# A change to a kernel

A Trainium2 kernel in raw Bass. Each change is traced through the code before it is run; then its result is given, and at the end why.

## The inputs

From the reference program:

~~~python
kernel_name = 'mk_seq_postln_d1_jaxref_r2_e5f0d8'
~~~

The reference program's inputs, by name, type and shape:

~~~text
L0_attn_x: float32 [2, 4096, 512]
L0_attn_h_filter: float32 [4, 512]
L0_attn_g_filter: float32 [4, 512]
L0_attn_h_synth: float32 [4, 512]
L0_attn_g_synth: float32 [4, 512]
L0_attn_norm_gamma: float32 [512]
L0_attn_norm_beta: float32 [512]
L0_ffn_w_gate: int32 [1536, 512]
L0_ffn_w_up: int32 [1536, 512]
L0_ffn_w_down: int32 [512, 1536]
~~~

## The kernel

This version passes the check below. Parts that the changes do not touch are left out, as marked.

~~~python
from contextlib import ExitStack
import concourse.bass as bass
from concourse import mybir
P = 128
BATCHES, SEQ, C = 2, 4096, 512
HID = 1536
NC = C // P
NH = HID // P
TOK = 1024
PER_BATCH = SEQ // TOK
ITERS = BATCHES * PER_BATCH
BLK = 512
SUBS = TOK // P
DSUB = BLK // P
M1 = TOK // 2
M2 = TOK // 4
XW = TOK + 6
LW = M1 + 2
QW = M2 + 3
HEAD = 32
LN_EPS = 1e-5
ATTN_EPS = 1e-6
X1_SCALE = 2048.0
H_SCALE = 0.125
WSCALE = 1.0 / 127.0
PIECES = 12
PW = HID
F32 = mybir.dt.float32
F16 = mybir.dt.float16
I32 = mybir.dt.int32
ALU = mybir.AluOpType
ACT = mybir.ActivationFunctionType
# ... lines 33 to 74 stand in the diff
        (THEN, "turn", 0), (THEN, "turn", 1), (THIS, "conv1", 3), (THIS, "out1", 3), (THEN, "turn", 2),
# ... lines 76 to 82 stand in the diff
                 [("synth1a", _c), ("synth1b", _c)]
FIRST_NORM = []
# ... lines 85 to 92 stand in the diff
              out):
    q_dram = nc.dram_tensor("q_scratch", [P, BATCHES, NC, SEQ // 4 + 3], F32, kind="Internal").ap()
    h2_dram = nc.dram_tensor("h2_scratch", [P, BATCHES, NC, SEQ // 4 + 3], F32, kind="Internal").ap()
    with ExitStack() as ctx:
        def sb(name, shape, dt=F32):
            return ctx.enter_context(nc.sbuf_tensor(name, shape, dt))
        def sem(name):
            return ctx.enter_context(nc.semaphore(name))
        w16 = sb("w16", [P, PIECES * PW], F16)
        coef = sb("coef", [P, NC, NCOEF])
        gamma_b = sb("gamma_b", [P, C])
        beta_b = sb("beta_b", [P, C])
        edge_sb = sb("edge_sb", [P, 2 * ITERS])
        ident = sb("ident", [P, P])
        mask = sb("mask", [P, P])
        zeros = sb("zeros", [P, 16])
        minus_half = sb("minus_half", [P, 1])
        eps1 = sb("eps1", [P, 1])
        xa = sb("xa", [P, NC, XW])
        l1 = sb("l1", [P, NC, LW])
        l2 = sb("l2", [P, NC, M2])
        h2 = sb("h2", [P, NC, M2])
        keys = sb("keys", [P, NC, M2])
        kv_sum = sb("kv_sum", [P, NC * P])
# ... lines 117 to 123 left out
        xb = sb("xb", [P, NC, XW])
# ... lines 125 to 127 left out
        h1 = h1_mem[:, :].rearrange("p (c n) -> p c n", c=NC)
# ... lines 129 to 132 left out
        s_chan = sb("s_chan", [P, NC, TOK])
        x1 = sb("x1", [P, SUBS, C])
        junk = sb("junk", [P, C], F16)
        st1 = sb("st1", [P, SUBS, 6])
        mv1 = sb("mv1", [P, SUBS, 2])
        rs1 = sb("rs1", [P, SUBS, 2])
        rs2 = sb("rs2", [P, SUBS, 6])
# ... lines 140 to 145 left out
        gate_s = sb("gate_s", [P, 2, BLK])
        h_f = sb("h_f", [P, 2, BLK])
        z = sb("z", [P, DSUB, C])
        rs3 = sb("rs3", [P, DSUB, 6])
        minus_part = sb("minus_part", [P, 1])
        ps_gu = [[ctx.enter_context(nc.psum_tensor(f"ps_{n}{k}", [P, BLK], F32)) for n in ("gate", "up")]
                 for k in range(2)]
        ps_d = [ctx.enter_context(nc.psum_tensor(f"ps_down{k}", [P, C], F32)) for k in range(2)]
        ps_x = ctx.enter_context(nc.psum_tensor("ps_x", [P, 512], F32))
        ps_y = ctx.enter_context(nc.psum_tensor("ps_y", [P, 512], F32))
        ld_const, zero_pads = sem("ld_const"), sem("zero_pads")
        ld_w = [sem(f"ld_w{n}") for n in range(3)]
        ld_xa = [sem(f"ld_xa{c}") for c in range(NC)]
        ld_xb, ld_q, ld_h2 = sem("ld_xb"), sem("ld_q"), sem("ld_h2")
        ld_xt = [sem(f"ld_xt{n}") for n in range(4)]
        st_q, st_h2 = sem("st_q"), sem("st_h2")
        st_out = [sem(f"st_out{t}") for t in range(DSUB)]
        set_dve, set_pool, coef_ready, w_cast = sem("set_dve"), sem("set_pool"), sem("coef_ready"), sem("w_cast")
        sums_zero = sem("sums_zero")
        l1_first, band2_first, low1_step, band2_step = (sem("l1_first"), sem("band2_first"), sem("low1_step"),
                                                        sem("band2_step"))
        exp_done, keys_step, turned, turn_out = sem("exp_done"), sem("keys_step"), sem("turned"), sem("turn_out")
        kv_ready, kv_added, blocks_step = sem("kv_ready"), sem("kv_added"), sem("blocks_step")
        diag_ready, conv1_ready, conv2_ready = sem("diag_ready"), sem("conv1_ready"), sem("conv2_ready")
# ... lines 170 to 176 stand in the diff
                                                           sem("var2"), sem("rstd2"), sem("shift2"))
        x1_ready, x1_turned, x1_hi_ready, x1_lo_ready = (sem("x1_ready"), sem("x1_turned"), sem("x1_hi_ready"),
                                                         sem("x1_lo_ready"))
        gu_ready, silu_done, h_mul, hi_done, lo_done = (sem("gu_ready"), sem("silu_done"), sem("h_mul"),
                                                        sem("hi_done"), sem("lo_done"))
        d_ready, z_done, nmean3, z_squares = sem("d_ready"), sem("z_done"), sem("nmean3"), sem("z_squares")
        var3, rstd3, shift3, out_done = sem("var3"), sem("rstd3"), sem("shift3"), sem("out_done")
        def hold(eng, semaphore, value):
            eng.wait_ge(semaphore, value)
            eng.nop(nofuse=True)
        def before(steps):
            def run(names, index, batch):
                for name, n in names:
                    if name in steps:
                        steps[name](index, batch, n)
            return run
        def diag(n):
            return z[:, n // 4, (n % 4) * P:(n % 4 + 1) * P]
        def before_analyses(eng, steps):
            def analysis(a, batch=0):
                for which, name, n in OPEN:
                    if name not in steps:
                        continue
                    if which is THIS:
                        steps[name](a, batch, n)
                    elif not first(a):
                        steps[name](a - 1, 0, n)
            analysis(0)
            analysis(1)
# ... lines 206 to 214 stand in the diff
            body(2, 0, True, True)
            body(3, 0, False, True)
            with eng.Fori(PER_BATCH, ITERS - 1) as i:
                body(i, 1, False, False)
            body(ITERS - 1, 1, False, True)
        def beside(b, k, i, batch, analysis, last, steps):
            for which, name, n in BESIDE.get((b, k), []):
                if name not in steps:
                    continue
                if which is NOW:
# ... lines 225 to 232 stand in the diff
            def load_xa(a, c):
                sp.dma_start(xa[:, c, :], x_chan[:, bass.ds(a, 1), c, :]).then_inc(ld_xa[c], 16)
            def low1(a, batch, p):
                if isinstance(a, int) and a == ITERS - 1:
                    return
                hold(sp, low1_step, (2 * a + p) * N_LOW1 + 6)
                load_xa(a + 1, 2 * p)
                load_xa(a + 1, 2 * p + 1)
            def keys_store(a, batch, _):
                at = (a - PER_BATCH * batch) * M2 + 1
                hold(sp, band2_step, (a + 1) * NC * N_BAND2)
                sp.dma_start(h2_dram[:, batch, :, bass.ds(at, M2)], h2[:, :, :]).then_inc(st_h2, 16)
                hold(sp, keys_step, (a + 1) * N_KEYS)
                sp.dma_start(q_dram[:, batch, :, bass.ds(at, M2)], keys[:, :, :]).then_inc(st_q, 16)
            def load_xb(j):
                sp.dma_start(xb[:, :, :], x_chan[:, bass.ds(j, 1), :, :].rearrange("p a c n -> p (a c) n")
                             ).then_inc(ld_xb, 16)
            def load_bands(j, batch):
                at = (j - PER_BATCH * batch) * M2
                hold(sp, st_q, 16 * PER_BATCH * (batch + 1))
                hold(sp, st_h2, 16 * PER_BATCH * (batch + 1))
                sp.dma_start(q_in[:, :, :], q_dram[:, batch, :, bass.ds(at, QW)]).then_inc(ld_q, 16)
                sp.dma_start(h2_in[:, :, :], h2_dram[:, batch, :, bass.ds(at, QW)]).then_inc(ld_h2, 16)
            def load_xt(j, t):
                sp.dma_start(xt[:, t % 4, :], x_tok[bass.ds(j * TOK + t * P, P), :]).then_inc(ld_xt[t % 4], 16)
            def after_norm2(j, batch, t):
                if isinstance(j, int) and j == ITERS - 1 and t >= 4:
                    return
                hold(sp, r_ready, SUBS * j + t + 1)
                load_xt(j + (t + 4) // SUBS, (t + 4) % SUBS)
            def load_weights(a, batch, _):
                if isinstance(a, int) and a == PER_BATCH:
                    return
                for n in range(3):
                    if not first(a):
                        hold(sp, w_cast, 3 * a)
                    sp.dma_start(stage[:, n * PW:(n + 1) * PW], weights[:, bass.ds((a * 3 + n) * PW, PW)]
                                 ).then_inc(ld_w[n], 16)
            def out1(a, batch, c):
                if c == 3:
                    low1(a, batch, 1)
            def first_bands(a, batch, _):
                if isinstance(a, int) and a == PER_BATCH - 1:
                    hold(sp, zero_pads, 64)
# ... lines 277 to 283 stand in the diff
            for dst, src in ((coef[:, :, 0:16], taps), (edge_sb[:, :], edge), (ident[:, :], identity),
                             (mask[:, :], block_mask), (head_of[:, :, :], head_mask),
                             (spread[:, :, :], head_spread), (gamma_b[:, :], gamma), (beta_b[:, :], beta)):
                sp.dma_start(dst, src).then_inc(ld_const, 16)
            hold(sp, set_dve, 1)
            for dram in (q_dram, h2_dram):
                for at, width in ((0, 1), (SEQ // 4 + 1, 2)):
                    sp.dma_start(dram[:, :, :, at:at + width], zeros[:, 0:8 * width].rearrange(
                        "p (b c w) -> p b c w", b=BATCHES, c=NC), allow_slow_non_contiguous=True
                        ).then_inc(zero_pads, 16)
            load_xb(0)
            before_analyses(sp, {**steps, "out1": out1, "weights": load_weights, "kv": first_bands})
            run(FIRST_NORM, 0, 0)
            def body(i, batch, analysis, last):
                more = not (last and batch == 1)
# ... lines 299 to 307 stand in the diff
                            B = 2 * i + b
                            hold(sp, out_done, DSUB * B + t + 1)
                            sp.dma_start(out[bass.ds(B * BLK + t * P, P), :], z[:, t, :]).then_inc(st_out[t], 16)
            iterations(sp, body)
            for t in range(DSUB):
                hold(sp, st_out[t], 16 * (2 * ITERS + 1))
        @block.tensor
# ... lines 315 to 329 stand in the diff
                    mm = pe.transpose(bank[:, n * P:(n + 1) * P], src, ident[:, :])
                mm.then_inc(turned, 1)
            def kv(a, batch, _):
                pe.wait_ge(turn_out, NC * (a + 1))
                for c in range(NC):
                    for n in range(2):
                        mm = pe.matmul(ps_x[:, c * P:(c + 1) * P], kvt[:, c, n * P:(n + 1) * P],
                                       kvt[:, c, (2 + n) * P:(3 + n) * P], start=(n == 0), stop=(n == 1))
                mm.then_inc(kv_ready, 1)
# ... lines 339 to 346 stand in the diff
                    mm = pe.matmul(ps_y[0:HEADS, 0:QW], z_heads[:, c, :], q_in[:, c, :], start=(c == 0),
                                   stop=(c == NC - 1))
                mm.then_inc(den_ready, 1)
# ... lines 350 to 357 stand in the diff
                    pe.wait_ge(att_done, NC * j + c)
                pe.matmul(ps_y[:, 0:QW], spread[:, c, :], den[:, :], start=True, stop=True)
                pe.matmul(ps_x[:, 0:QW], kv_blocks[:, c, :], q_in[:, c, :], start=True, stop=True
# ... lines 361 to 372 stand in the diff
            def norm3(j, batch, t):
                s = SUBS * j + t
                pe.wait_ge(x1_ready, s + 1)
                if t == 0:
# ... lines 377 to 384 stand in the diff
            steps = {"turn": turn, "kv": kv, "dens": dens, "attend": attend, "norm1": norm1, "norm3": norm3}
            def gate_up(B, b, k):
                if k == 0:
                    pe.wait_ge(x1_hi_ready, DSUB * (B + 1))
                    pe.wait_ge(x1_lo_ready, DSUB * (B + 1))
                pe.wait_ge(h_mul, NH * B + k + 1)
                for g in range(2):
                    for c in range(NC):
                        w = w16[:, (g * NC + c) * PW + k * P:(g * NC + c) * PW + (k + 1) * P]
                        pe.matmul(ps_gu[k % 2][g][:, :], w, x1_hi[:, b, c, :], start=(c == 0), stop=False)
                        mm = pe.matmul(ps_gu[k % 2][g][:, :], w, x1_lo[:, b, c, :], start=False, stop=(c == NC - 1))
                mm.then_inc(gu_ready, 1)
            def down(B, t):
                pe.wait_ge(z_done, DSUB * B + t + 1)
                for k in range(NH):
                    if t == 0 and k >= NH - 3:
                        pe.wait_ge(hi_done, NH * B + k + 1)
                        pe.wait_ge(lo_done, NH * B + k + 1)
                    elif t == 0 and k == 0:
                        pe.wait_ge(hi_done, NH * B + NH - 3)
                        pe.wait_ge(lo_done, NH * B + NH - 3)
                    w = w16[:, 2 * NC * PW + k * C:2 * NC * PW + (k + 1) * C]
                    pe.matmul(ps_d[t % 2][:, :], h_hi[:, k, t * P:(t + 1) * P], w, start=(k == 0), stop=False)
                    mm = pe.matmul(ps_d[t % 2][:, :], h_lo[:, k, t * P:(t + 1) * P], w, start=False,
                                   stop=(k == NH - 1))
                mm.then_inc(d_ready, 1)
            def body(i, batch, analysis, last):
                for b in range(2):
                    for k in range(NH):
                        gate_up(2 * i + b, b, k)
                        beside(b, k, i, batch, analysis, last, steps)
                    for t in range(DSUB):
                        beside(b, NH + t, i, batch, analysis, last, steps)
# ... lines 418 to 427 left out
            def conv2(a, batch, c):
                pe.wait_ge(low1_step, (2 * a + 2) * N_LOW1)
# ... lines 430 to 436 left out
            before_analyses(pe, {**steps, "conv1": conv1, "conv2": conv2})
            run = before(steps)
            run(FIRST_MIX + FIRST_NORM, 0, 0)
            pe.wait_ge(w_cast, PIECES)
            iterations(pe, body)
        @block.scalar
        def _(act):
            def first_tap(dst, src, c, tap, done):
                nc.scalar.activation(dst, src, ACT.Copy, scale=coef[:, c, tap:tap + 1]).then_inc(done, 1)
            def low1(a, batch, p):
                for c in (2 * p, 2 * p + 1):
                    act.wait_ge(ld_xa[c], 16 * (a + 1))
                    if c == 0 and not first(a):
                        act.wait_ge(band2_step, NC * N_BAND2 * a)
                    first_tap(l1[:, c, :], xa[:, c, 0:2 * LW - 1:2], c, H0, l1_first)
            def band2(a, batch, c):
                act.wait_ge(low1_step, (2 * a + c // 2 + 1) * N_LOW1)
                if c == 0 and not first(a):
                    act.wait_ge(keys_step, N_KEYS * a)
                    act.wait_ge(turned, NC * a)
                    act.wait_ge(st_h2, 16 * a)
                first_tap(l2[:, c, :], l1[:, c, 0:2 * M2 - 1:2], c, H0, band2_first)
                first_tap(h2[:, c, :], l1[:, c, 0:2 * M2 - 1:2], c, G0, band2_first)
            def exp(a, batch, _):
                act.wait_ge(band2_step, NC * N_BAND2 * (a + 1))
                nc.scalar.activation(keys[:, :, :], keys[:, :, :], ACT.Exp).then_inc(exp_done, 1)
# ... lines 463 to 470 stand in the diff
            def high1(j, batch, p):
# ... lines 472 to 481 stand in the diff
            def synth2(j, batch, c):
# ... lines 483 to 489 stand in the diff
            def attend(j, batch, c):
                act.wait_ge(qk_ready, NC * j + c + 1)
                if not (isinstance(j, int) and NC * j + c < 2):
                    act.wait_ge(syn2_step, N_SYN2 * (NC * j + c - 1))
                nc.scalar.activation(att[:, c % 2, :], ps_y[:, 0:QW], ACT.Copy).then_inc(rden_out, 1)
            def normq(j, batch, t):
                act.wait_ge(nmean2, SUBS * j + t + 1)
                nc.scalar.activation(junk[:, :], x1[:, t, :], ACT.Square, bias=rs2[:, t, 1:2],
                                     accum_out=rs2[:, t, 2:3]).then_inc(r_squares, 1)
            def normx(j, batch, t):
                act.wait_ge(shift2, SUBS * j + t + 1)
                act.wait_ge(r_squares, SUBS * j + t + 1)
                nc.scalar.activation(x1[:, t, :], x1[:, t, :], ACT.Identity, bias=rs2[:, t, 5:6],
                                     scale=rs2[:, t, 4:5]).then_inc(x1_ready, 1)
            def norm3(j, batch, t):
                act.wait_ge(x1_turned, SUBS * j + t + 1)
                nc.scalar.activation(x1_hi[:, t // DSUB, :, (t % DSUB) * P:(t % DSUB + 1) * P],
                                     ps_y[:, :].rearrange("p (c n) -> p c n", c=NC), ACT.Copy
                                     ).then_inc(x1_hi_ready, 1)
            early = {"low1": low1, "band2": band2, "high1": high1, "attend": attend, "synth2": synth2,
                     "norm3": norm3}
            late = {"exp": exp, "turn": turn, "normq": normq, "normx": normx}
            def out1(a, batch, c):
                half = LW // 2
                act.wait_ge(conv1_ready, 2 * a + c - 1)
                nc.scalar.activation(l1[:, c, 0:half], ps_gu[c - 2][0][:, 0:half], ACT.Copy)
                nc.scalar.activation(l1[:, c, half:LW], ps_gu[c - 2][1][:, 0:half], ACT.Copy
                                     ).then_inc(l1_first, 1)
            def out2(a, batch, c):
                act.wait_ge(conv2_ready, 2 * a + c - 1)
                for g, band in enumerate((l2, h2)):
                    nc.scalar.activation(band[:, c, :], ps_d[c - 2][:, g * M2:(g + 1) * M2], ACT.Copy
                                         ).then_inc(band2_first, 1)
            def cast_weights(a, batch, _):
                if isinstance(a, int) and a == PER_BATCH:
                    return
                for n in range(3):
                    act.wait_ge(ld_w[n], 16 * (a + 1))
                    nc.scalar.activation(w16[:, bass.ds((a * 3 + n) * PW, PW)], stage[:, n * PW:(n + 1) * PW],
                                         ACT.Copy).then_inc(w_cast, 1)
            act.wait_ge(coef_ready, 6)
            before_analyses(act, {**early, **late, "out1": out1, "out2": out2, "cast": cast_weights})
            run = before({**early, **late})
            run(FIRST_MIX + FIRST_NORM, 0, 0)
            def normalise(B, t):
                act.wait_ge(shift3, DSUB * B + t + 1)
                nc.scalar.activation(z[:, t, :], z[:, t, :], ACT.Identity, bias=rs3[:, t, 5:6],
                                     scale=rs3[:, t, 4:5]).then_inc(out_done, 1)
            def body(i, batch, analysis, last):
                for b in range(2):
                    B = 2 * i + b
                    for k in range(NH):
# ... lines 542 to 544 left out
                        beside(b, k, i, batch, analysis, last, early)
                        act.wait_ge(h_mul, NH * B + k + 3)
                        nc.scalar.activation(h_hi[:, k, :], h_f[:, k % 2, :], ACT.Copy).then_inc(hi_done, 1)
                        beside(b, k, i, batch, analysis, last, late)
                    for t in range(DSUB):
                        beside(b, NH + t, i, batch, analysis, last, early)
                        if t > 0:
                            normalise(B, t - 1)
                        beside(b, NH + t, i, batch, analysis, last, late)
# ... lines 554 to 559 left out
        def _(pool):
# ... lines 561 to 569 left out
            def norm1(j, batch, t):
                s = SUBS * j + t
# ... lines 572 to 580 left out
            def norm1_and_x(j, batch, t):
                xbeta(j, batch, t)
                norm1(j, batch, t)
            def norm2(j, batch, t):
                pool.wait_ge(r_ready, SUBS * j + t + 1)
                nc.gpsimd.tensor_tensor(rs2[:, t, 1:2], rs2[:, t, 0:1], minus_part[:, :], ALU.mult
                                        ).then_inc(nmean2, 1)
            def scale_and_shift(rs, n, squares, eps, shrink, var, rstd, shift):
                hold(pool, squares, n)
# ... lines 590 to 595 left out
            def normq(j, batch, t):
                scale_and_shift(rs2[:, t, :], SUBS * j + t + 1, r_squares, LN_EPS, X1_SCALE ** -2,
                                var2, rstd2, shift2)
            steps = {"norm1": norm1_and_x, "norm2": norm2, "normq": normq}
            before(steps)(FIRST_NORM, 0, 0)
            def body(i, batch, analysis, last):
                for b in range(2):
                    for k in range(NH + DSUB):
                        beside(b, k, i, batch, analysis, last, steps)
# ... lines 605 to 614 left out
        def _(dve):
# ... lines 616 to 620 left out
            for dst, a, b in ((S12, S0 + 1, S0 + 2), (S01, S0, S0 + 1), (S23, S0 + 2, S0 + 3),
                              (T12, T0 + 1, T0 + 2), (T01, T0, T0 + 1), (T23, T0 + 2, T0 + 3)):
# ... lines 623 to 627 left out
            def tap(acc, src, c, n, add=None):
                return V.scalar_tensor_tensor(out=acc, in0=src, scalar=coef[:, c, n:n + 1],
                                              in1=acc if add is None else add, op0=ALU.mult, op1=ALU.add)
# ... lines 631 to 633 left out
            def pair_taps(dst, src, p, g, j, first_done, step, base):
                for k in range(1, 4):
                    for u in range(2):
# ... lines 637 to 641 left out
                        tap(dst[:, c, :], src[:, c, k:k + 2 * LW - 1:2], c, g + k).then_inc(step, 1)
# ... lines 643 to 645 left out
            def low1(a, batch, p):
                pair_taps(l1, xa, p, H0, a, l1_first, low1_step, (2 * a + p) * N_LOW1)
            def band2(a, batch, c):
                n = (NC * a + c) * N_BAND2
                dve.wait_ge(low1_step, (2 * a + c // 2 + 1) * N_LOW1)
                dve.wait_ge(band2_first, 2 * (NC * a + c + 1))
                for k in range(1, 4):
                    for which, (band, g) in enumerate(((l2, H0), (h2, G0))):
                        if k > 1:
                            dve.wait_ge(band2_step, n + 2 * (k - 1) + which - 1)
                        tap(band[:, c, :], l1[:, c, k:k + 2 * M2 - 1:2], c, g + k).then_inc(band2_step, 1)
                dve.wait_ge(band2_step, n + 5)
                if c == 0 and not first(a):
                    dve.wait_ge(turned, NC * a)
                    dve.wait_ge(st_q, 16 * a)
                V.tensor_scalar(keys[:, c, :], l2[:, c, :], 0.0, None, ALU.min).then_inc(band2_step, 1)
            def keys_sum(a, batch, _):
                dve.wait_ge(exp_done, a + 1)
                for c in range(NC):
                    V.scalar_tensor_tensor(out=keys[:, c, :], in0=l2[:, c, :], scalar=0.0, in1=keys[:, c, :],
                                           op0=ALU.max, op1=ALU.add, accum_out=z_part[:, c:c + 1]
                                           ).then_inc(keys_step, 1)
                dve.wait_ge(keys_step, N_KEYS * a + NC)
                V.tensor_tensor(z_sum[:, :], z_sum[:, :], z_part[:, :], ALU.add).then_inc(keys_step, 1)
            def kv(a, batch, _):
                dve.wait_ge(kv_ready, a + 1)
                V.tensor_tensor(kv_sum[:, :], ps_x[:, :], kv_sum[:, :], ALU.add).then_inc(kv_added, 1)
            def blocks(a, batch, _):
                dve.wait_ge(kv_added, PER_BATCH * (batch + 1))
                V.tensor_tensor(kv_blocks[:, :, :], kv_sum[:, :].rearrange("p (c n) -> p c n", c=NC),
                                mask[:, None, :].to_broadcast([P, NC, P]), ALU.mult).then_inc(blocks_step, 1)
                dve.wait_ge(keys_step, N_KEYS * PER_BATCH * (batch + 1))
# ... lines 678 to 680 left out
            def high1(j, batch, p):
                pair_taps(h1, xb, p, G0, j, h1_first, high1_step, (2 * j + p) * N_HIGH1)
            def dens(j, batch, _):
# ... lines 684 to 687 left out
            def attend(j, batch, c):
                dve.wait_ge(rden_out, NC * j + c + 1)
                V.tensor_tensor(att[:, c % 2, :], ps_x[:, 0:QW], att[:, c % 2, :], ALU.mult).then_inc(att_done, 1)
            def synth2(j, batch, c):
                n = (NC * j + c) * N_SYN2
                u = M2 + 1
                a_, h_ = att[:, c % 2, :], h2_in[:, c, :]
                odd, even = low[:, c % 2, 0:2 * u - 1:2], low[:, c % 2, 1:2 * u:2]
                dve.wait_ge(low_first, 2 * (NC * j + c + 1))
                tap(even, h_[:, 1:1 + u], c, T12).then_inc(syn2_step, 1)
                tap(odd, h_[:, 1:1 + u], c, T23).then_inc(syn2_step, 1)
                dve.wait_ge(syn2_step, n + 1)
                tap(even, h_[:, 2:2 + u], c, T0 + 3).then_inc(syn2_step, 1)
                dve.wait_ge(att_done, NC * j + c + 1)
                dve.wait_ge(syn2_step, n + 2)
                tap(odd, a_[:, 0:u], c, S01).then_inc(syn2_step, 1)
                dve.wait_ge(syn2_step, n + 3)
                tap(even, a_[:, 0:u], c, S0).then_inc(syn2_step, 1)
                dve.wait_ge(syn2_step, n + 4)
                tap(odd, a_[:, 1:1 + u], c, S23).then_inc(syn2_step, 1)
                dve.wait_ge(syn2_step, n + 5)
                tap(even, a_[:, 1:1 + u], c, S12).then_inc(syn2_step, 1)
                dve.wait_ge(syn2_step, n + 7)
                tap(even, a_[:, 2:2 + u], c, S0 + 3).then_inc(syn2_step, 1)
# ... lines 712 to 745 stand in the diff
            def norm1(j, batch, t):
                s = SUBS * j + t
                dve.wait_ge(s_ready, s + 1)
                V.bn_stats(st1[:, t, :], ps_x[:, :]).then_inc(s_stats, 1)
                aggregate(mv1[:, t, :], st1[:, t, :], s_stats, s + 1).then_inc(s_mv, 1)
                dve.wait_ge(s_mv, s + 1)
                V.scalar_tensor_tensor(out=x1[:, t, :], in0=ps_x[:, :], scalar=mv1[:, t, 0:1],
                                       in1=gamma_b[:, :], op0=ALU.subtract, op1=ALU.mult).then_inc(s_centred, 1)
            def norm2(j, batch, t):
                s = SUBS * j + t
                dve.wait_ge(s_centred, s + 1)
                dve.wait_ge(x_beta, s + 1)
                dve.wait_ge(rstd1, s + 1)
                V.scalar_tensor_tensor(out=x1[:, t, :], in0=x1[:, t, :], scalar=rs1[:, t, 1:2],
                                       in1=xt[:, t % 4, :], op0=ALU.mult, op1=ALU.add,
                                       accum_out=rs2[:, t, 0:1]).then_inc(r_ready, 1)
            def norm3(j, batch, t):
                dve.wait_ge(x1_hi_ready, SUBS * j + t + 1)
                cols = slice((t % DSUB) * P, (t % DSUB + 1) * P)
                V.tensor_tensor(x1_lo[:, t // DSUB, :, cols], ps_y[:, :].rearrange("p (c n) -> p c n", c=NC),
                                x1_hi[:, t // DSUB, :, cols], ALU.subtract).then_inc(x1_lo_ready, 1)
            steps = {"low1": low1, "band2": band2, "keys": keys_sum, "kv": kv, "blocks": blocks, "high1": high1,
                     "dens": dens, "attend": attend, "synth2": synth2, "synth1a": synth1a, "synth1b": synth1b,
                     "norm1": norm1, "norm2": norm2, "norm3": norm3}
            def out1(a, batch, c):
                dve.wait_ge(l1_first, NC * a + c + 1)
                edges(l1[:, c, :], a).then_inc(low1_step, N_LOW1 // 2)
            def out2(a, batch, c):
                dve.wait_ge(band2_first, 2 * (NC * a + c + 1))
                V.tensor_scalar(keys[:, c, :], l2[:, c, :], 0.0, None, ALU.min).then_inc(band2_step, N_BAND2)
            def kv_add(a, batch, _):
                kv(a, batch, 0)
                if isinstance(a, int) and a == PER_BATCH - 1:
                    blocks(a, batch, 0)
                    dve.wait_ge(blocks_step, N_BLOCKS)
# ... lines 781 to 783 left out
            before_analyses(dve, {**{name: steps[name] for name in steps if name != "kv"}, "out1": out1,
                                  "out2": out2, "kv_add": kv_add})
            run = before(steps)
            run(FIRST_MIX + FIRST_NORM, 0, 0)
            def body(i, batch, analysis, last):
                for b in range(2):
                    B = 2 * i + b
                    for k in range(NH):
# ... lines 792 to 796 left out
                        beside(b, k, i, batch, analysis, last, steps)
# ... lines 798 to 800 left out
                    for t in range(DSUB):
                        n = DSUB * B + t
                        beside(b, NH + t, i, batch, analysis, last, steps)
# ... lines 804 to 810 left out
def kernel(L0_attn_x, L0_attn_h_filter, L0_attn_g_filter, L0_attn_h_synth, L0_attn_g_synth,
# ... lines 812 to 818 left out
    x_chan = np.stack([padded[:, j // PER_BATCH, :, j % PER_BATCH * TOK:j % PER_BATCH * TOK + XW]
# ... lines 820 to 830 left out
    edge[:, 0::PER_BATCH, 0] = 0.0
    edge[:, PER_BATCH - 1::PER_BATCH, 1] = 0.0
# ... lines 833 to 849 left out
~~~

## The check

Each version is built for the chip and then run in the instruction-level simulator with its race detector on. The run must end, and the outputs must be finite and agree with the reference within bounds. A version can fail by a data race, a semaphore race, a deadlock, NaN or inf, wrong values, a read of memory that it has not written, or a refusal by the build. The simulator fills memory that was never written with NaN and refuses most reads of bytes that still belong to an earlier tile.

## Change 1, to the kernel above

~~~diff
--- before.py
+++ after.py
@@ -33,42 +33,40 @@
 H0, G0, S0, T0 = 0, 4, 8, 12
 S12, S01, S23, T12, T01, T23 = 16, 17, 18, 19, 20, 21
 NCOEF = 22
-NEXT, NOW, ANA = "next iteration", "this iteration", "analysis"
+NEXT, NOW, ANA, LATE = "next iteration", "this iteration", "analysis", "close of the former analysis"
 BESIDE = {
-    (0, 0): [(NOW, "norm2", 4), (NOW, "normq", 4), (NOW, "norm1", 6)],
-    (0, 1): [(NOW, "normx", 4), (NOW, "norm2", 5), (NOW, "normq", 5), (NOW, "norm1", 7),
-             (ANA, "low1", 0)],
-    (0, 2): [(NOW, "norm3", 4), (NOW, "normx", 5), (NOW, "norm2", 6), (NOW, "normq", 6)],
-    (0, 3): [(NOW, "norm3", 5), (NOW, "normx", 6), (NOW, "norm2", 7), (NOW, "normq", 7),
-             (ANA, "low1", 1)],
-    (0, 4): [(NOW, "norm3", 6), (NOW, "normx", 7), (NEXT, "high1", 0)],
-    (0, 5): [(NOW, "norm3", 7)],
-    (0, 6): [(NEXT, "dens", 0)],
-    (0, 7): [(NEXT, "high1", 1)],
-    (0, 8): [(NEXT, "attend", 0), (NEXT, "synth2", 0)],
-    (0, 9): [(NEXT, "synth1a", 0)],
-    (0, 11): [(NEXT, "synth1b", 0)],
-    (0, 12): [(NEXT, "attend", 1), (NEXT, "synth2", 1)],
-    (0, 13): [(NEXT, "synth1a", 1)],
-    (0, 14): [(NEXT, "synth1b", 1)],
-    (0, 15): [(NEXT, "attend", 2), (NEXT, "synth2", 2)],
-    (1, 0): [(NEXT, "synth1a", 2)],
-    (1, 1): [(NEXT, "synth1b", 2)],
-    (1, 2): [(NEXT, "attend", 3), (NEXT, "synth2", 3)],
-    (1, 3): [(NEXT, "synth1a", 3)],
-    (1, 5): [(NEXT, "synth1b", 3), (ANA, "band2", 0)],
-    (1, 6): [(ANA, "band2", 1)],
-    (1, 7): [(NEXT, "norm1", 0), (ANA, "band2", 2)],
-    (1, 8): [(NEXT, "norm2", 0), (NEXT, "normq", 0), (NEXT, "norm1", 1), (ANA, "band2", 3), (ANA, "exp", 0)],
-    (1, 9): [(NEXT, "normx", 0), (NEXT, "norm2", 1), (NEXT, "normq", 1), (NEXT, "norm1", 2)],
-    (1, 10): [(NEXT, "norm3", 0), (NEXT, "normx", 1), (NEXT, "norm2", 2), (NEXT, "normq", 2),
-              (NEXT, "norm1", 3), (ANA, "keys", 0)],
-    (1, 11): [(NEXT, "norm3", 1), (NEXT, "normx", 2), (NEXT, "norm2", 3), (NEXT, "normq", 3)],
-    (1, 12): [(NEXT, "norm3", 2), (NEXT, "normx", 3), (ANA, "turn", 0), (ANA, "turn", 1), (ANA, "turn", 2),
-              (ANA, "turn", 3)],
-    (1, 13): [(ANA, "kv", 0), (NEXT, "norm3", 3), (ANA, "blocks", 0)],
-    (1, 14): [(NEXT, "norm1", 4)],
-    (1, 15): [(NEXT, "norm1", 5)],
+    (0, 0): [(NOW, "norm1", 4), (LATE, "keys", 0)],
+    (0, 1): [(NOW, "norm2", 4), (NOW, "normq", 4), (NOW, "norm1", 5)],
+    (0, 2): [(NOW, "normx", 4), (NOW, "norm2", 5), (NOW, "normq", 5), (ANA, "low1", 0)],
+    (0, 3): [(NOW, "norm3", 4), (NOW, "normx", 5), (NOW, "norm1", 6)],
+    (0, 4): [(NOW, "norm3", 5), (NOW, "norm2", 6), (NOW, "normq", 6), (NOW, "norm1", 7)],
+    (0, 5): [(NOW, "normx", 6), (NOW, "norm2", 7), (NOW, "normq", 7), (ANA, "low1", 1)],
+    (0, 6): [(NOW, "norm3", 6), (NOW, "normx", 7), (LATE, "turn", 0), (NEXT, "bands", 0)],
+    (0, 7): [(NOW, "norm3", 7), (LATE, "turn", 2)],
+    (0, 8): [(LATE, "turn", 1), (LATE, "turn", 3), (LATE, "kv", 0)],
+    (0, 9): [(LATE, "blocks", 0), (NEXT, "high1", 0)],
+    (0, 10): [(NEXT, "dens", 0)],
+    (0, 11): [(NEXT, "high1", 1)],
+    (0, 12): [(NEXT, "attend", 0), (NEXT, "synth1a", 0)],
+    (0, 13): [(NEXT, "synth2", 0), (NEXT, "synth1a", 1)],
+    (0, 14): [(NEXT, "attend", 1), (NEXT, "synth1a", 2)],
+    (0, 15): [(NEXT, "synth2", 1), (NEXT, "synth1a", 3)],
+    (1, 0): [(NEXT, "synth1b", 0)],
+    (1, 1): [(NEXT, "attend", 2)],
+    (1, 2): [(NEXT, "synth2", 2)],
+    (1, 3): [(NEXT, "synth1b", 1)],
+    (1, 4): [(NEXT, "attend", 3)],
+    (1, 5): [(NEXT, "synth2", 3)],
+    (1, 6): [(NEXT, "synth1b", 2)],
+    (1, 8): [(NEXT, "synth1b", 3)],
+    (1, 9): [(NEXT, "norm1", 0)],
+    (1, 10): [(NEXT, "norm2", 0), (NEXT, "normq", 0), (NEXT, "norm1", 1)],
+    (1, 11): [(NEXT, "normx", 0), (NEXT, "norm2", 1), (NEXT, "normq", 1), (NEXT, "norm1", 2)],
+    (1, 12): [(NEXT, "norm3", 0), (NEXT, "normx", 1), (NEXT, "norm2", 2), (NEXT, "normq", 2),
+              (NEXT, "norm1", 3), (ANA, "band2", 0)],
+    (1, 13): [(NEXT, "norm3", 1), (NEXT, "normx", 2), (NEXT, "norm2", 3), (NEXT, "normq", 3), (ANA, "band2", 1)],
+    (1, 14): [(NEXT, "norm3", 2), (NEXT, "normx", 3), (ANA, "band2", 2)],
+    (1, 15): [(NEXT, "norm3", 3), (ANA, "band2", 3), (ANA, "exp", 0)],
 }
 THEN, THIS = "former analysis", "this analysis"
 OPEN = [(THEN, "keys", 0), (THIS, "low1", 0), (THIS, "weights", 0), (THIS, "conv1", 2), (THIS, "out1", 2),
@@ -76,7 +74,6 @@
         (THEN, "turn", 3), (THIS, "band2", 0), (THIS, "band2", 1), (THIS, "conv2", 2), (THIS, "cast", 0),
         (THEN, "kv", 0), (THIS, "conv2", 3), (THEN, "kv_add", 0), (THIS, "out2", 2), (THIS, "out2", 3),
         (THIS, "exp", 0)]
-CLOSE = [(name, n) for which, name, n in OPEN if which is THEN]
 FIRST_MIX = [("high1", 0), ("dens", 0), ("high1", 1), ("attend", 0)]
 for _c in range(NC):
     FIRST_MIX += [("synth2", _c)] + ([("attend", _c + 1)] if _c + 1 < NC else []) + \
@@ -85,8 +82,8 @@
 for _s in range(7):
     FIRST_NORM += ([("norm3", _s - 3)] if 0 <= _s - 3 < 4 else []) + ([("normx", _s - 2)] if 0 <= _s - 2 < 4 else []) + \
                   ([("norm2", _s - 1), ("normq", _s - 1)] if 0 <= _s - 1 < 4 else []) + \
-                  ([("norm1", _s)] if _s < 6 else [])
-N_HIGH1, N_LOW1, N_BAND2, N_SYN2, N_SYN1, N_KEYS, N_BLOCKS = 8, 8, 7, 9, 10, 5, 5
+                  ([("norm1", _s)] if _s < 4 else [])
+N_HIGH1, N_LOW1, N_BAND2, N_SYN2, N_SYN1A, N_SYN1B, N_KEYS, N_BLOCKS = 8, 8, 7, 9, 5, 5, 5, 5
 AHEAD = PER_BATCH + 1
 HEADS = C // HEAD
 def mixer_ffn(nc, x_tok, x_chan, taps, gamma, beta, edge, weights, identity, block_mask, head_mask, head_spread,
@@ -170,7 +167,7 @@
         h1_first, low_first, high1_step = sem("h1_first"), sem("low_first"), sem("high1_step")
         den_ready, den_step, qk_ready, rden_out, att_done = (sem("den_ready"), sem("den_step"), sem("qk_ready"),
                                                              sem("rden_out"), sem("att_done"))
-        syn2_step, syn1_step = sem("syn2_step"), sem("syn1_step")
+        syn2_step, syn1a_step, syn1b_step = sem("syn2_step"), sem("syn1a_step"), sem("syn1b_step")
         s_ready, s_stats, s_mv, s_centred = sem("s_ready"), sem("s_stats"), sem("s_mv"), sem("s_centred")
         var1_eps, rstd1, x_beta = sem("var1_eps"), sem("rstd1"), sem("x_beta")
         r_ready, nmean2, r_squares, var2, rstd2, shift2 = (sem("r_ready"), sem("nmean2"), sem("r_squares"),
@@ -206,9 +203,10 @@
             with eng.Fori(2, PER_BATCH) as a:
                 analysis(a)
             analysis(PER_BATCH, 1)
-            before(steps)(CLOSE, PER_BATCH, 1)
         def first(index):
             return isinstance(index, int) and index == 0
+        def closed_before(j, batch):
+            return batch == 0 or (isinstance(j, int) and j == PER_BATCH)
         def iterations(eng, body):
             with eng.Fori(0, 2) as i:
                 body(i, 0, True, False)
@@ -225,8 +223,10 @@
                     steps[name](i, batch, n)
                 elif which is NEXT and not (last and batch == 1):
                     steps[name](i + 1, batch + (1 if last and not analysis else 0), n)
-                elif which is ANA and analysis and (name != "blocks" or last):
+                elif which is ANA and analysis:
                     steps[name](i + AHEAD, 1, n)
+                elif which is LATE and batch == 0 and (name != "blocks" or not analysis):
+                    steps[name](i + PER_BATCH, 1, n)
         block = ctx.enter_context(nc.Block())
         @block.sync
         def _(sp):
@@ -277,7 +277,10 @@
                     load_bands(0, 0)
                     for t in range(4):
                         load_xt(0, t)
-            steps = {"low1": low1, "keys": keys_store, "norm2": after_norm2}
+            def next_bands(j, batch, _):
+                hold(sp, syn2_step, N_SYN2 * NC * j)
+                load_bands(j, batch)
+            steps = {"low1": low1, "keys": keys_store, "norm2": after_norm2, "bands": next_bands}
             run = before(steps)
             for c in range(NC):
                 load_xa(0, c)
@@ -299,9 +302,8 @@
                 for b in range(2):
                     for k in range(NH + DSUB):
                         if (b, k) == (0, 0) and more:
-                            hold(sp, syn1_step, N_SYN1 * NC * (i + 1))
+                            hold(sp, syn1a_step, N_SYN1A * NC * (i + 1))
                             load_xb(i + 1)
-                            load_bands(i + 1, batch + (1 if last and not analysis else 0))
                         beside(b, k, i, batch, analysis, last, steps)
                         if k >= NH:
                             t = k - NH
@@ -315,15 +317,14 @@
         def _(pe):
             def turn(a, batch, c):
                 bank = (ps_x, ps_y)[c % 2]
-                beside_mix = batch == 1 and not (isinstance(a, int) and a == PER_BATCH)
                 if c == 0:
                     pe.wait_ge(keys_step, (a + 1) * N_KEYS - 1)
-                    if not first(a):
+                    if batch == 1:
+                        pe.wait_ge(s_centred, SUBS * (a - PER_BATCH + 1))
+                    elif not first(a):
                         pe.wait_ge(kv_added, a)
-                    if beside_mix:
-                        pe.wait_ge(s_centred, SUBS * (a - PER_BATCH) + 4)
-                if c == 1 and beside_mix:
-                    pe.wait_ge(x1_lo_ready, SUBS * (a - PER_BATCH) + 3)
+                if c == 1 and batch == 1:
+                    pe.wait_ge(x1_lo_ready, SUBS * (a - PER_BATCH + 1))
                 if c >= 2:
                     pe.wait_ge(turn_out, NC * a + c - 1)
                 for n, src in enumerate((keys[:, c, 0:P], keys[:, c, P:2 * P], l2[:, c, 0:P], l2[:, c, P:2 * P])):
@@ -339,8 +340,8 @@
             def dens(j, batch, _):
                 pe.wait_ge(ld_q, 16 * (j + 1))
                 pe.wait_ge(blocks_step, N_BLOCKS * (batch + 1))
-                if first(j):
-                    pe.wait_ge(turn_out, NC * AHEAD)
+                if closed_before(j, batch):
+                    pe.wait_ge(turn_out, NC * (j + PER_BATCH))
                 else:
                     pe.wait_ge(x1_lo_ready, SUBS * j)
                 for c in range(NC):
@@ -350,8 +351,8 @@
             def attend(j, batch, c):
                 if c == 0:
                     pe.wait_ge(den_step, 2 * (j + 1))
-                    if first(j):
-                        pe.wait_ge(kv_added, AHEAD)
+                    if closed_before(j, batch):
+                        pe.wait_ge(kv_added, j + PER_BATCH)
                     else:
                         pe.wait_ge(s_centred, SUBS * j)
                 else:
@@ -361,12 +362,10 @@
                           ).then_inc(qk_ready, 1)
             def norm1(j, batch, t):
                 if t == 0:
-                    pe.wait_ge(syn1_step, N_SYN1 * NC * (j + 1))
+                    pe.wait_ge(syn1b_step, N_SYN1B * NC * (j + 1))
                     pe.wait_ge(att_done, NC * (j + 1))
                 else:
                     pe.wait_ge(s_centred, SUBS * j + t)
-                if t == 4 and batch == 0:
-                    pe.wait_ge(kv_added, j + AHEAD)
                 for c in range(NC):
                     mm = pe.transpose(ps_x[:, c * P:(c + 1) * P], s_chan[:, c, t * P:(t + 1) * P], ident[:, :])
                 mm.then_inc(s_ready, 1)
@@ -377,8 +376,6 @@
                     pe.wait_ge(att_done, NC * (j + 1))
                 else:
                     pe.wait_ge(x1_lo_ready, s)
-                if t == 3 and batch == 0:
-                    pe.wait_ge(turn_out, NC * (j + AHEAD))
                 for c in range(NC):
                     mm = pe.transpose(ps_y[:, c * P:(c + 1) * P], x1[:, t, c * P:(c + 1) * P], ident[:, :])
                 mm.then_inc(x1_turned, 1)
@@ -463,8 +460,8 @@
             def turn(a, batch, c):
                 act.wait_ge(turned, NC * a + c + 1)
                 if c == 0:
-                    if batch == 1 and not (isinstance(a, int) and a == PER_BATCH):
-                        act.wait_ge(syn1_step, N_SYN1 * NC * (a - PER_BATCH + 1))
+                    if batch == 1:
+                        act.wait_ge(syn1a_step, N_SYN1A * NC * (a - PER_BATCH + 1))
                     if not first(a):
                         act.wait_ge(kv_ready, a)
                 nc.scalar.activation(kvt[:, c, :], (ps_x, ps_y)[c % 2][:, :], ACT.Copy).then_inc(turn_out, 1)
@@ -472,10 +469,8 @@
                 if p == 0:
                     act.wait_ge(ld_xb, 16 * (j + 1))
                     if not first(j):
-                        act.wait_ge(syn1_step, N_SYN1 * NC * j)
-                    if first(j):
-                        act.wait_ge(kv_ready, AHEAD)
-                    elif batch == 0 or isinstance(j, int):
+                        act.wait_ge(syn1a_step, N_SYN1A * NC * j)
+                    if closed_before(j, batch):
                         act.wait_ge(kv_ready, j + PER_BATCH)
                 for c in (2 * p, 2 * p + 1):
                     first_tap(h1[:, c, :], xb[:, c, 0:2 * LW - 1:2], c, G0, h1_first)
@@ -483,7 +478,7 @@
                 if c == 0:
                     act.wait_ge(ld_h2, 16 * (j + 1))
                 if not (isinstance(j, int) and NC * j + c < 2):
-                    act.wait_ge(syn1_step, N_SYN1 * (NC * j + c - 1))
+                    act.wait_ge(syn1b_step, N_SYN1B * (NC * j + c - 1))
                 u = M2 + 1
                 first_tap(low[:, c % 2, 0:2 * u - 1:2], h2_in[:, c, 0:u], c, T01, low_first)
                 first_tap(low[:, c % 2, 1:2 * u:2], h2_in[:, c, 0:u], c, T0, low_first)
@@ -712,34 +707,34 @@
                 dve.wait_ge(syn2_step, n + 8)
                 edges(low[:, c % 2, :], j).then_inc(syn2_step, 1)
             def synth1a(j, batch, c):
-                n = (NC * j + c) * N_SYN1
+                n = (NC * j + c) * N_SYN1A
                 even, odd = s_chan[:, c, 0:TOK - 1:2], s_chan[:, c, 1:TOK:2]
                 dve.wait_ge(high1_step, (2 * j + c // 2 + 1) * N_HIGH1)
                 if c == 0 and not first(j):
                     dve.wait_ge(s_ready, SUBS * j)
-                tap(even, h1[:, c, 0:M1], c, T0, xb[:, c, 3:3 + TOK - 1:2]).then_inc(syn1_step, 1)
-                tap(odd, h1[:, c, 1:1 + M1], c, T01, xb[:, c, 4:4 + TOK - 1:2]).then_inc(syn1_step, 1)
-                dve.wait_ge(syn1_step, n + 1)
-                tap(even, h1[:, c, 1:1 + M1], c, T12).then_inc(syn1_step, 1)
-                dve.wait_ge(syn1_step, n + 2)
-                tap(odd, h1[:, c, 2:2 + M1], c, T23).then_inc(syn1_step, 1)
-                dve.wait_ge(syn1_step, n + 3)
-                tap(even, h1[:, c, 2:2 + M1], c, T0 + 3).then_inc(syn1_step, 1)
+                tap(even, h1[:, c, 0:M1], c, T0, xb[:, c, 3:3 + TOK - 1:2]).then_inc(syn1a_step, 1)
+                tap(odd, h1[:, c, 1:1 + M1], c, T01, xb[:, c, 4:4 + TOK - 1:2]).then_inc(syn1a_step, 1)
+                dve.wait_ge(syn1a_step, n + 1)
+                tap(even, h1[:, c, 1:1 + M1], c, T12).then_inc(syn1a_step, 1)
+                dve.wait_ge(syn1a_step, n + 2)
+                tap(odd, h1[:, c, 2:2 + M1], c, T23).then_inc(syn1a_step, 1)
+                dve.wait_ge(syn1a_step, n + 3)
+                tap(even, h1[:, c, 2:2 + M1], c, T0 + 3).then_inc(syn1a_step, 1)
             def synth1b(j, batch, c):
-                n = (NC * j + c) * N_SYN1
+                n = (NC * j + c) * N_SYN1B
                 even, odd = s_chan[:, c, 0:TOK - 1:2], s_chan[:, c, 1:TOK:2]
                 lw = low[:, c % 2, :]
                 dve.wait_ge(syn2_step, (NC * j + c + 1) * N_SYN2)
-                dve.wait_ge(syn1_step, n + 4)
-                tap(odd, lw[:, 1:1 + M1], c, S01).then_inc(syn1_step, 1)
-                dve.wait_ge(syn1_step, n + 5)
-                tap(even, lw[:, 0:M1], c, S0).then_inc(syn1_step, 1)
-                dve.wait_ge(syn1_step, n + 6)
-                tap(odd, lw[:, 2:2 + M1], c, S23).then_inc(syn1_step, 1)
-                dve.wait_ge(syn1_step, n + 7)
-                tap(even, lw[:, 1:1 + M1], c, S12).then_inc(syn1_step, 1)
-                dve.wait_ge(syn1_step, n + 9)
-                tap(even, lw[:, 2:2 + M1], c, S0 + 3).then_inc(syn1_step, 1)
+                dve.wait_ge(syn1a_step, (NC * j + c) * N_SYN1A + 4)
+                tap(odd, lw[:, 1:1 + M1], c, S01).then_inc(syn1b_step, 1)
+                dve.wait_ge(syn1a_step, (NC * j + c + 1) * N_SYN1A)
+                tap(even, lw[:, 0:M1], c, S0).then_inc(syn1b_step, 1)
+                dve.wait_ge(syn1b_step, n + 1)
+                tap(odd, lw[:, 2:2 + M1], c, S23).then_inc(syn1b_step, 1)
+                dve.wait_ge(syn1b_step, n + 2)
+                tap(even, lw[:, 1:1 + M1], c, S12).then_inc(syn1b_step, 1)
+                dve.wait_ge(syn1b_step, n + 4)
+                tap(even, lw[:, 2:2 + M1], c, S0 + 3).then_inc(syn1b_step, 1)
             def aggregate(dst, src, stats, value):
                 hold(dve, stats, value)
                 return V.bn_aggr(dst, src)
~~~

### Trace

1. The hunks, in the diff's order.
 - `BESIDE` is rewritten: a kind `LATE` is added, former-analysis steps move to b=0 of the next iteration, a `bands` step appears, and `synth1a`/`synth1b` are placed apart.
 - `CLOSE` is removed. `FIRST_NORM` now covers norm1 for t<4. `N_SYN1` splits into `N_SYN1A` and `N_SYN1B`, both 5.
 - Semaphore `syn1_step` splits into `syn1a_step` and `syn1b_step`.
 - `before(steps)(CLOSE, PER_BATCH, 1)` goes, and `closed_before` is new.
 - `beside`: `LATE` runs when batch == 0, with index i+4. `blocks` runs only when `not analysis`.
 - sync: `next_bands` waits on `syn2_step`, and the load of `xb` waits on `syn1a_step`.
 - PE: waits of `turn`, `dens`, `attend`, `norm1`, `norm3` (banks ps_x, ps_y).
 - ACT: waits of `turn`, `high1`, `synth2`.
 - DVE: `synth1a` and `synth1b` counts.

2. Which analyses run. `before_analyses` runs a=0..4, with closing steps for a-1, so 0..3 are closed. Iterations are i=0,1 (batch 0, analysis True), i=2 (0, True, last True), i=3 (0, False, True), i=4..6 (batch 1), and i=7. ANA runs at i=0,1,2 with a=i+5=5,6,7. LATE runs at i=0..3 with a=4..7. Thus 4 is opened by `before_analyses` and closed at i=0, and 7 is opened at i=2 and closed at i=3. `blocks` runs at i=3 only, and its wait is kv_added >= 8. The counts close.

3. Bands for NEXT. The batch argument is `batch + (1 if last and not analysis else 0)`: i=3 gives j=4, batch 1. At i=2, last and analysis are both True, so batch is 0 and j=3. `load_bands(4,1)` waits st_q >= 128, that is the stores of a=0..7. On sync at i=3, `LATE keys` (a=7) sits at (0,0), before `bands` at (0,6). The order closes.

4. Does the `keys_store` wait for `band2_step` (a+1)*28 suit a=4 at i=0 (0,0)? band2 of a=4 comes from `before_analyses`, whose `out2` gives `N_BAND2` for two chunks and band2 14 for the others. Yes. The `exp` for a=4 is in `OPEN` as THIS. `keys_sum` on DVE waits exp_done >= 5, which is issued.

5. Sync order at i=0: at (0,0), `hold(syn1a_step, 20*(i+1))`, which the first mix supplies (`FIRST_MIX` holds synth1a for j=0). Then xb(1) is loaded. Readers of xb are high1 (ACT and DVE) and synth1a. synth1a of each c waits high1_step, and the last synth1a increments follow all taps. The first two taps read xb, with 5 increments per c, so 20 is reached only when all are done. This closes.
 The `bands` hold is syn2_step >= 36*j with j=i+1, so 36 at i=0: synth2 of j=0 done. q_in readers are PE `dens` and `attend` of j-1. synth2's wait on att_done for c=3 implies attend c=3 is done, and PE completes matmuls in program order. h2_in readers: ACT `low_first`, waited by synth2, and the taps of DVE synth2 itself. This closes.

6. sync `low1` in BESIDE, at (0,2) and (0,5): `hold(low1_step, (2a+p)*8+6)`. DVE low1 sits in the same slots, and ACT `early` too. The sync queue order at (0,6) `bands` has nothing ahead needing later work. `after_norm2` at (0,1),(0,2),(0,4),(0,5) holds r_ready, from DVE norm2 in the same slots. For t=4 it loads xt(j+1,0) into slot 0. norm2 t=4 reads slot 0, done by r_ready. The pool's xbeta writes xt at norm1 t. Does norm1 t=4 at (0,0) find xt 4 loaded? It was issued by after_norm2 t=0 at (1,10) or in FIRST_NORM. Fine.

7. `FIRST_NORM` now has norm1 t=0..3, normx to 3, norm3 to 3. BESIDE: norm1 0..3 at NEXT and 4..7 at NOW; norm2 4 at (0,1) follows norm1 4. normx 4 is at (0,2), norm3 4 at (0,3). norm1 6 waits s_centred >= 8i+6, from norm1 5 in the earlier slot (0,1). In (0,4) norm2 6 precedes norm1 7; norm1 6 was at (0,3). The chain closes.

8. PE `turn` at i=0, a=4, batch 1: turn 0 at (0,6) waits s_centred >= 8*(4-4+1)=8, norm1 t=7 of j=0 at (0,4). turn 2 at (0,7) writes ps_x and waits turn_out >= 4a+c-1.

   Order is now turn 0, turn 2, turn 1, turn 3. The waits are counts: turn c=2 waits turn_out >= 4a+1: turn 0 evacuated. It is right since the first turn in order is 0. turn c=1 waits x1_lo_ready >= 8, no turn_out wait; norm3 7 at (0,7) is in the same slot list before turn 2, so reachable. turn c=3 uses ps_y and waits turn_out >= 4a+2. In the order 0,2,1,3, the second increment is turn 2's, not turn 1's. Whether turn 1 has left ps_y is a matter for the ACT waits.

9. ACT `turn`: `act.wait_ge(turned, NC * a + c + 1)`. For the second call, c=2 asks turned >= 4a+3. But PE has issued turn 0, turn 2, and turn 1 next.
   PE after turn 2 has turned=4a+2. At (0,8) PE does turn 1, giving 4a+3, then turn 3, which waits turn_out >= 4a+2. ACT is at turn 2, which passes at turned >= 4a+3, then gives turn_out 4a+2.
   Does PE reach turn 1 while ACT stands at (0,7)? PE must first do gate_up(B,b,8), which waits h_mul >= NH*B+9. ACT `early`/`silu` for k=7 precedes, and `turn` is in `late`, so hi_done for k=7 is done. h_mul increments come from lines left out; gate_up k waits NH*B+k+1 while ACT's k wait is k+3, so h_mul carries an offset of 2: gate_up k=8 needs h_mul >= 9, met by ACT's k=6 requirement. So PE reaches turn 1 at k=8.

10. What remains at (0,8): PE turn 1 waits x1_lo_ready >= 8. That is DVE norm3 7 at (0,7), which needs ACT `x1_hi_ready`; ACT norm3 is in `early`, before `late` turn. Satisfied. So turned=4a+3 and ACT's turn 2 passes, turn_out=4a+2.
   PE turn 3 writes ps_y after turn_out >= 4a+2. ACT's next turn 1 waits turned >= 4a+2, already met, and reads ps_y. Nothing makes turn 3 on PE wait for that copy: turn_out 4a+2 was the copy of turn 2 from ps_x. PE then transposes turn 3 into ps_y while ACT copies turn 1 from ps_y.

11. Is there some other ordering on it? Between turn 1 and turn 3 on PE at (0,8) both lie in one list with no gate_up between. ACT between turn 2 (slot 7, late) and turn 1 (slot 8, late) has slot 8's silu and hi copy, so the copy of turn 1 is later still. PE's only wait for c=3 is turn_out. With turn_out at 4a+2 once turn 2's copy is done, turn 3 proceeds and overwrites turn 1's data in ps_y unordered with ACT's read. Hence kvt[:, 1, :] may hold turn 3's data, and the two accesses share a bank. The Trainium skill's PSUM page says a TensorE write and a ScalarE read of one bank × quadrant at once is a collision.

12. Does ACT's slot 8 silu hold things so PE cannot arrive? It only delays ACT. gate_up 8 is already issued before turn 1, so ACT's slot 8 silu needs nothing after it on PE. The race needs no special schedule.

13. Remaining places, briefly. `kv` waits turn_out >= 4(a+1), all copies. `dens` at i=0 (j=1, batch 0) waits turn_out >= 4*5=20, a=4 closed at (0,8). j=4 with int i=3 waits 32. For j=0, 16, closed by analysis 4's `THEN` steps. kvt writes over s_chan or xb-like memory wait syn1a/kv_ready. `synth1b` waits on both counts: odd after 5c+4, even after 5(c+1). These are consistent.

14. Weighing: the deciding item is the slot order turn 0, 2, 1, 3 against count waits written for 0, 1, 2, 3. No deadlock arises, since step 9's chain proceeds. The forecast is an unordered PE write (turn 3) against the ACT read (turn 1) of ps_y at i=0, reported by the race detector before any output is compared.

Verdict before the run: it fails with a data race (chance of passing: 7 in 100).

### Result

The version failed with a data race.

~~~text
PsumBankConflict: PSUM bank conflict (core 0): Activation READ(ps_y) and the earlier PE WRITE(ps_y) both use PSUM bank 7, partitions 0-31, and nothing orders them: the earlier instruction is PE instruction #492 and engine Activation is only synchronized with PE instructions through #488.
Prior Instruction I-1510 :  PE Matmult out=[dt.float32@ps_y_set+384:[[512, 128], [1, 128]]] in=[dt.float32@ident_set:[[128, 128], [1, 128]], dt.float32@l2_set+896:[[1024, 128], [1, 128]]] start_tensor_calc=True stop_tensor_calc=True is_transpose=True tile_size=(128, 128) tile_position=(0, 0)  update:S[turned]++1
Current Instruction I-5632 : ACT Activation wait:S[turned]>=R[Activation_tmp_5629] out=[dt.float32@h1_mem_set+512:[[2056, 128], [1, 512]]] in=[dt.float32@ps_y_set:[[512, 128], [1, 512]], 0, 1, 0] func=ActivationFunctionType.Copy  update:S[turn_out]++1
~~~

## Trying a fix

Step 11 found this. The PE write, reading `l2_set+896`, is turn 3's last transpose; the Activation read of `ps_y`, writing `h1_mem_set+512`, is turn 1's copy, synchronised only through PE #488, before #492. Restoring order 0, 1, 2, 3 makes every `turn_out` count name its own bank's copy.

~~~diff
--- before.py
+++ after.py
@@ -43,6 +43,6 @@
     (0, 5): [(NOW, "normx", 6), (NOW, "norm2", 7), (NOW, "normq", 7), (ANA, "low1", 1)],
     (0, 6): [(NOW, "norm3", 6), (NOW, "normx", 7), (LATE, "turn", 0), (NEXT, "bands", 0)],
-    (0, 7): [(NOW, "norm3", 7), (LATE, "turn", 2)],
-    (0, 8): [(LATE, "turn", 1), (LATE, "turn", 3), (LATE, "kv", 0)],
+    (0, 7): [(NOW, "norm3", 7), (LATE, "turn", 1)],
+    (0, 8): [(LATE, "turn", 2), (LATE, "turn", 3), (LATE, "kv", 0)],
     (0, 9): [(LATE, "blocks", 0), (NEXT, "high1", 0)],
     (0, 10): [(NEXT, "dens", 0)],
~~~

Turn 3 now waits for `turn_out` 4a+2, which is turn 1's copy, and turn 2 waits for turn 0's. Turn 1 follows `norm3` 7 in its own slot, whose Activation part runs in `early`, so it can proceed. `kv` still shares slot (0, 8) with two copies; that is live if the vector engine's left-out multiply likely precedes its `kv`. The rescheduled bands and split counters could still hide a second fault, but their printed waits agree. Chance of passing: 83 in 100.

The patched version passed the check.

The pass confirms, for the simulator, that with turns 0, 1, 2, 3 the existing waits order every reuse of `ps_x` and `ps_y`; the patched version was not run on a chip. It cures the fault and adds no wait. It gives up only the placing of turn 2 in slot (0, 7), ahead of turn 1. The forecast's doubt about the left-out multiply was a guess, and the pass shows only that nothing deadlocked there.

## Why change 1 failed

A count wait names no chunk: `turn_out` at 4a+c-1 means, for both c = 2 and c = 3, that chunk c-2 has left its bank only if the first two copies are those of chunks 0 and 1, in that order. The rule comes from the code's counts. Before the change, slot (1, 12) listed the turns in the order 0, 1, 2, 3. A chip would be harmed too: kvt chunk 1 can receive chunk 3's data, and an overlapping write and read is a bank collision by the Trainium skill's PSUM page (not run).

The trace in hindsight. Steps 8 to 12 decided it. They follow the counts to turn_out = 4a+2 and name the exact pair: PE's chunk 3 write against ACT's chunk 1 read of ps_y.

Step 13 guessed at left-out lines, and named the wrong memory: "kvt writes over s_chan or xb-like memory". The message puts the copy's output in h1_mem, at +512. The `turn` wait on syn1a_step fits that, since synth1a reads h1.

Step 9 leaned on left-out h_mul increments. The run did reach ACT's copy after PE #492, which supports that PE was not stuck there.

The patched version keeps the split counters, the LATE scheme and the moved bands, so its pass bears out, for the simulator, the orders and counts that steps 3, 5, 7 and 13 found consistent.

To carry over. When a schedule reorders steps whose waits are formulas in the chunk index, replay each count in the new order and ask which chunk's increment actually meets it, above all where two chunks share a PSUM bank.
